# A change to a kernel

A Trainium2 kernel in raw Bass. Each change is traced through the code before it is run; then its result is given, and at the end why.

## The inputs

From the reference program:

~~~python
kernel_name = 'mk_adaln_d1_jaxref_r4_51b11c'
_drawn_inputs = setup_inputs
def setup_inputs(seed: int=0):
    np.random.seed(seed)
    _w = jnp.asarray
    def _L0_attn_setup():
        import jax, jax.numpy as jnp
        import numpy as np
        EMBED_DIM = 256
        NUM_HEADS = 16
        HEAD_DIM = EMBED_DIM // NUM_HEADS
        key = jax.random.key(seed)
        k1, k2, k3, k4 = jax.random.split(key, 4)
        B, S, D = (2, 512, EMBED_DIM)
        x = jax.random.normal(k1, (B, S, D), dtype=jnp.float32)
        xpos = jax.random.randint(k2, (B, S), 0, 512, dtype=jnp.int32)
        qkv_w = jax.random.normal(k3, (3 * D, D), dtype=jnp.float32) * D ** (-0.5)
        proj_w = jax.random.normal(k4, (D, D), dtype=jnp.float32) * D ** (-0.5)
        proj_b = jnp.zeros((D,), dtype=jnp.float32)
        return {'x': x, 'xpos': xpos, 'qkv_w': qkv_w, 'proj_w': proj_w, 'proj_b': proj_b}
    _L0_attn_in = _L0_attn_setup()
    def _L0_ffn_setup():
        import jax, jax.numpy as jnp
        import numpy as np
        B, T, D, H, R, N = (16, 256, 256, 64, 64, 8)
        key = jax.random.key(seed)
        ks = jax.random.split(key, 8)
        s = lambda k, shape, fan: jax.random.normal(k, shape, jnp.float32) / np.sqrt(fan)
        return {'x': jax.random.normal(ks[0], (B, T, D), jnp.float32), 'W_base': s(ks[1], (D, D), D), 'b_base': jnp.zeros((D,), jnp.float32), 'W_enc': s(ks[2], (N, D, H), D), 'b_enc': jnp.zeros((N, H), jnp.float32), 'W_dec': s(ks[3], (N, H, D), H), 'b_dec': jnp.zeros((N, D), jnp.float32), 'W_down': s(ks[4], (N, D, R), D), 'b_down': jnp.zeros((N, R), jnp.float32), 'W_up': s(ks[5], (N, R, D), R), 'b_up': jnp.zeros((N, D), jnp.float32), 'connected_idx': jnp.arange(N, dtype=jnp.int32)}
    _L0_ffn_in = _L0_ffn_setup()
    _L0_c = _w((lambda *s: np.random.randn(*s).astype(np.float32) * 0.05)(4, 256))
    _L0_wmod = _w((lambda *s: np.random.randn(*s).astype(np.float32) * 0.05)(256, 6 * 256) * 256 ** (-0.5))
    _d = {'L0_attn_x': _L0_attn_in['x'], 'L0_attn_xpos': _L0_attn_in['xpos'], 'L0_attn_qkv_w': _L0_attn_in['qkv_w'], 'L0_attn_proj_w': _L0_attn_in['proj_w'], 'L0_attn_proj_b': _L0_attn_in['proj_b'], 'L0_ffn_W_base': _L0_ffn_in['W_base'], 'L0_ffn_b_base': _L0_ffn_in['b_base'], 'L0_ffn_W_enc': _L0_ffn_in['W_enc'], 'L0_ffn_b_enc': _L0_ffn_in['b_enc'], 'L0_ffn_W_dec': _L0_ffn_in['W_dec'], 'L0_ffn_b_dec': _L0_ffn_in['b_dec'], 'L0_ffn_W_down': _L0_ffn_in['W_down'], 'L0_ffn_b_down': _L0_ffn_in['b_down'], 'L0_ffn_W_up': _L0_ffn_in['W_up'], 'L0_ffn_b_up': _L0_ffn_in['b_up'], 'L0_ffn_connected_idx': _L0_ffn_in['connected_idx'], 'L0_c': _L0_c, 'L0_wmod': _L0_wmod}
    _x0 = _d['L0_attn_x']
    _d['L0_attn_x'] = jax.random.normal(jax.random.fold_in(jax.random.key(seed), 1), (4, 1024, 256), dtype=_x0.dtype)
    del _x0
    return _d
def setup_inputs(seed=0):
    import zlib
    import numpy as np
    out = dict(_drawn_inputs(seed))
    spreads = {'L0_attn_proj_b': (0.0, 0.565),
     'L0_ffn_b_base': (0.0, 0.316),
     'L0_ffn_b_enc': (0.0, 0.1),
     'L0_ffn_b_dec': (0.0, 0.1),
     'L0_ffn_b_down': (0.0, 0.472),
     'L0_ffn_b_up': (0.0, 0.343)}
    factors = {'L0_attn_qkv_w': 2.818, 'L0_attn_proj_w': 2.766}
    for name, (base, spread) in spreads.items():
        noise = np.random.default_rng([zlib.crc32(name.encode()), seed]).standard_normal(out[name].shape)
        drawn = base * np.exp(spread * noise) if base else spread * noise
        out[name] = jnp.asarray(drawn.astype(out[name].dtype))
    for name, factor in factors.items():
        out[name] = (out[name] * factor).astype(out[name].dtype)
    return out
~~~

## The kernel

This version passes the check below. Parts that the changes do not touch are left out, as marked.

~~~python
from collections import Counter, deque
from contextlib import ExitStack
import concourse.bass as bass
from concourse import mybir
F = mybir.dt.float32
R = mybir.dt.float32r
I32 = mybir.dt.int32
U32 = mybir.dt.uint32
ACT = mybir.ActivationFunctionType
ALU = mybir.AluOpType
AX = mybir.AxisListType
NB, T, D = 4, 1024, 256
NH, HD = 16, 16
NE, H = 8, 64
QC = 48
QM = QC + 2
UB = 64
# ... lines 18 to 30 stand in the diff
LEAD = 48
MB, EB, XB = (0, 1, 2), (3, 4, 5), 6
SEQ = [(gi, c) for gi in range(4 * NB - 3) for c in range(2)]
SEQ += [(4 * NB - 3 + g, c) for c in range(2) for g in range(3)]
LAST = NB - 1
def plan():
    due = {}
    def at(u, *steps):
        due.setdefault(u, []).extend(steps)
# ... lines 40 to 44 left out
    for b in range(NB + 1):
        B = UB * b
        if b >= 1:
            q = b - 1
            halves = ((B - 23, (0, 1)), (B, (2, 3))) if q == LAST else ((B, (0, 1, 2, 3)),)
            for u, ks in halves:
# ... lines 51 to 63 stand in the diff
        if b < NB:
            u = B + (20 if b == LAST else 53)
            at(u, ("prep", b), ("wbload", b))
# ... lines 67 to 69 left out
            at(u + 2, ("prepb", b), ("wload", b), ("scale", b))
        if b + 1 < NB:
            for k in range(4):
# ... lines 73 to 78 stand in the diff
    kind, b, a = s[0], s[1], s[2:]
    if kind == "mturn":
# ... lines 81 to 85 left out
    if kind == "orec":
        return [(("oget", *s[1:]), 2)]
    if kind == "osum":
        return [(("orec", *s[1:]), 0.8)]
# ... lines 90 to 96 stand in the diff
        return [(("ln1turn", b, a[0] - 1), 0)] if a[0] else []
    if kind == "ln1s":
        return [(("ln1load", b, a[0]), 1)]
# ... lines 100 to 117 left out
    if kind == "proj":
        return [(("onorm", b, i, a[0] // 2), 0.7) for i in range(2)] + [(("addx", b, a[0]), 1)]
    if kind == "bn2":
        return [(("proj", b, a[0]), 0)]
# ... lines 122 to 147 stand in the diff
        return [(("select", b), 0)]
    if kind == "mid":
        return [(("fetch", b), 4)]
# ... lines 151 to 158 left out
def order():
# ... lines 160 to 275 left out
    credit, at, pv = 0.0, 0, 0
# ... lines 277 to 333 left out
    def now(*steps):
        for s in steps:
            if s not in done:
# ... lines 337 to 360 stand in the diff
    for k in (2, 3):
        fill(base[k], 0, 1)
    now(("mid", q, 0), ("mid", q, 1), *(("out", q, k) for k in range(4)))
    return out
class Steps:
    def __init__(self):
        self.list, self.nth, self.turn = order(), {}, {}
        kinds, uses, at = Counter(), Counter(), {}
        begun, unfinished, burst = False, set(), -1
        for n, s in enumerate(self.list):
            s, piece = s if isinstance(s[0], tuple) else (s, 0)
# ... lines 372 to 382 left out
            if s[0] == "E" and kinds["M"] == NM:
                bank = min(range(5), key=lambda x: at.get(x, -1))
            elif s[0] == "E":
                bank = min(EB, key=lambda x: at.get(x, -1))
                burst = n
            elif s[0] == "M":
                bank = s[1] % 5 if s[1] < LEAD else min(MB, key=lambda x: at.get(x, -1))
                burst = n
            elif s[0] in BANKED:
# ... lines 392 to 398 left out
                bank = min((i for i in free if i not in taken), key=lambda x: at.get(x, -1))
# ... lines 400 to 406 left out
class Link:
    def __init__(self, sem):
        self.sem, self.n = sem, 0
    def up(self):
        self.n += 1
        return self.sem, 1
    def now(self):
        return self.sem, self.n
# ... lines 415 to 417 left out
    def wait_ge(self, sem, n):
        if n > self.seen.get(id(sem), 0):
            self.seen[id(sem)] = n
            self.e.wait_ge(sem, n)
def adaln_block(nc, x, wqkvT, wpT, pb, wbase, bbase, wenc, benc, bencc, wdec, wdecT, bdecT,
                wdown, bdown, wup, bup, cidx, cT, wmod, consts, out):
    ctx = ExitStack()
    with ctx:
        def sb(name, shape, dt=F):
            return ctx.enter_context(nc.sbuf_tensor(name, shape, dt))
        def sem(name):
            return ctx.enter_context(nc.semaphore(name))
        pM = ctx.enter_context(nc.psum_tensor("pM", [128, 3, 512], F))
        pE = ctx.enter_context(nc.psum_tensor("pE", [128, 3, 512], F))
        pO = ctx.enter_context(nc.psum_tensor("pO", [128, 512], F))
# ... lines 433 to 439 stand in the diff
        P = sb("P", [128, 3, 4, 512])
        hi = sb("hi", [128, T], R)
        lo = sb("lo", [128, T], R)
        osb = sb("osb", [128, 512])
        AT = sb("AT", [128, 2, T])
        asum = sb("asum", [128, 512])
        orow = sb("orow", [128, 32])
        xin = sb("xin", [128, 2, D])
        h1T = sb("h1T", [128, 2, T])
        h2f = sb("h2f", [128, 2, 512])
# ... lines 450 to 457 stand in the diff
        wbh = sb("wbh", [128, 2, D], R)
        wbl = sb("wbl", [128, 2, D], R)
# ... lines 460 to 462 left out
        ww = sb("ww", [128, 4, 128])
        wdn = sb("wdn", [128, 2, H])
        wdh = sb("wdh", [128, 2, H], R)
# ... lines 466 to 478 stand in the diff
        sbc = sb("sbc", [128, 4])
        ones = sb("ones", [128, 8])
# ... lines 481 to 484 left out
        mv2 = sb("mv2", [128, 8, 2])
        rs2 = sb("rs2", [128, 2, 8])
        nh = sb("nh", [128, 8])
        mx = sb("mx", [128, 2, 16, 2])
# ... lines 489 to 512 stand in the diff
        sel = sb("sel", [1, 8, 8])
        selu = sb("selu", [1, 8], U32)
        seli = sb("seli", [1, 1], I32)
        ident = cst[:, 0:128]
# ... lines 517 to 528 stand in the diff
        out_tiles = out.rearrange("b (t p) d -> b p t d", p=128)
        wmod_c = wmod.rearrange("(c p) n -> p c n", p=128)
        S = Steps()
        nth, turn = S.nth, S.turn
        s_full = [sem(f"full{i}") for i in range(7)]
        s_free = [sem(f"free{i}") for i in range(7)]
        s_pv = sem("pv")
        s_sgexp, s_hi, s_osb, s_xsq = (sem(n) for n in ("sgexp", "hi", "osb", "xsq"))
        s_sg, s_ca, s_modT, s_gates, s_zero = (sem(n) for n in ("sg", "ca", "modT", "gates", "zero"))
        s_mv1, s_xn0, s_mxc, s_mv2, s_XL = (sem(n) for n in ("mv1", "xn0", "mxc", "mv2", "XL"))
# ... lines 539 to 544 stand in the diff
            sem(n) for n in ("hh", "hl", "hL", "wen", "wdn", "wdL"))
        s_wpg, s_wbg, s_x2, s_xone, s_wug, s_plink = (sem(n) for n in ("wpg", "wbg", "x2", "xone", "wug", "plink"))
        d_cst, d_cT, d_wmod0, d_wmod1, d_wqkv, d_kone, d_modd = (
            sem("d_" + n) for n in ("cst", "cT", "wmod0", "wmod1", "wqkv", "kone", "modd"))
        d_xin0 = [sem(f"d_xin{k}") for k in range(4)]
# ... lines 550 to 558 left out
        def bank(s):
            i = turn[s][0]
            return pM[:, i, :] if i < 3 else pE[:, i - 3, :] if i < 6 else pX[:, :]
# ... lines 562 to 564 left out
        def full(*s):
            i, n = turn[s]
            return s_full[i], n + 1
        def emptied(*s):
            i, n = turn[s]
            return s_free[i], n + 1
        def fills(s):
            return s_full[turn[s][0]], 1
        def empties(s):
            return s_free[turn[s][0]], 1
# ... lines 575 to 578 left out
        def operand(buf, gi, j, rows, sl):
            base = 64 * (j % 2)
# ... lines 581 to 597 left out
        def halves(gi):
            if gi == 1:
                return h2h[:, 0, :], h2h[:, 1, :]
# ... lines 601 to 606 stand in the diff
            return mm(o, xl, wh, False, stop)
# ... lines 608 to 611 left out
        def tensor(e):
            pe = Waits(e)
            def mm(o, lhsT, rhs, start=True, stop=True):
                return e.matmul(o, lhsT, rhs, start=start, stop=stop)
            for s in S.list:
                s, piece = step(s)
# ... lines 618 to 736 left out
                elif kind == "proj":
# ... lines 738 to 748 left out
                    if t == 1:
                        a.then_inc(*fills(s))
                elif kind == "xturn":
                    b, k = s[1:]
# ... lines 753 to 759 stand in the diff
                    c = piece
# ... lines 761 to 764 left out
                    sl = slice(128 * t, 128 * t + 128)
# ... lines 766 to 801 stand in the diff
                        pe.wait_ge(*split(b, k, c))
# ... lines 803 to 882 left out
        def scalar(e):
# ... lines 884 to 886 left out
            for s in S.list:
                s, piece = step(s)
                kind = s[0]
                last = piece == PIECES.get(kind, 1) - 1
                if kind == "E":
                    u, j = s[1:]
                    if u < 3:
# ... lines 894 to 899 stand in the diff
                    hq = s[1] // 8
# ... lines 901 to 903 left out
                    e.activation(osb[:, :], pO[:, :], ACT.Copy).then_inc(s_osb, 1)
                elif kind == "mturn":
                    hq = s[1]
                    if hq >= 2:
# ... lines 908 to 914 stand in the diff
                elif kind == "modmm":
                    j = s[1]
                    act.wait_ge(*full(*s))
                    e.activation(modr[:, 512 * j:512 * j + 512], bank(s)[0:NB, :], ACT.Copy).then_inc(*empties(s))
# ... lines 919 to 953 left out
                elif kind == "xturn":
                    b, k = s[1:]
                    c, th = k % 2, k // 2
                    if b:
                        act.wait_ge(*full("select", b - 1))
# ... lines 959 to 964 stand in the diff
                                 scale=modT2[:, 2 + c, b:b + 1],
                                 accum_out=xbar[:, c, th:th + 1]).then_inc(*empties(s))
                elif kind == "xhi" and not (s[1] == LAST and s[2] > 1):
                    b, k = s[1:]
                    c, th = k % 2, k // 2
# ... lines 970 to 975 stand in the diff
                        act.wait_ge(*emptied("xturn", b, 2 * th + c))
                        act.wait_ge(s_wbg, b + 1)
                        act.wait_ge(s_xsq, 4 * b + 2 * th + c)
                        e.activation(junkx[:, :], h2f[:, c, :], ACT.Square,
                                     accum_out=xsq[:, 2 * th + c:2 * th + c + 1]).then_inc(s_xsq, 1)
# ... lines 981 to 990 left out
        def vector(e):
# ... lines 992 to 1010 left out
            for s in S.list:
# ... lines 1012 to 1110 left out
                elif kind == "ln2s":
                    b, k = s[1:]
                    dve.wait_ge(*link.now())
                    for t in (2 * k, 2 * k + 1):
                        a = e.bn_aggr(mv2[:, t, :], st2[:, t, :])
                    a.then_inc(s_mv2, 1)
# ... lines 1117 to 1125 stand in the diff
                    dve.wait_ge(d_w[8], 16)
                    e.tensor_scalar(nbe[:, :], nbe[:, :], -1.0, None, ALU.mult).then_inc(s_nbe, 1)
                    dve.wait_ge(*full(*s))
                    e.tensor_copy(modT2[:, :, :].rearrange("p a b -> p (a b)"),
                                  bank(s)[:, 0:16]).then_inc(*empties(s))
                    dve.wait_ge(*emptied(*s))
                    e.engine_nop().then_inc(s_modT2, 1)
# ... lines 1133 to 1177 stand in the diff
                    dve.wait_ge(*full(*s))
                    e.tensor_tensor(sl, bank(s).rearrange("p (t n) -> p t n", t=2), sl,
# ... lines 1180 to 1192 stand in the diff
                elif s == ("xhi", LAST, 3):
                    dve.wait_ge(*full("out", LAST - 1, 3))
# ... lines 1195 to 1258 left out
                elif kind == "setupc":
# ... lines 1260 to 1264 left out
                    a.then_inc(*empties(s))
        def gpsimd(e):
            pool = Waits(e)
            link = Link(s_plink)
            e.memset(ones[:, :], 1.0)
# ... lines 1270 to 1275 stand in the diff
                if kind == "ln1s":
                    b, k = s[1:]
                    pool.wait_ge(s_mv1, nth[s])
                    e.tensor_scalar(rs1[:, k, 0, :], mv1[:, k, :, 1], EPS, None, ALU.add).then_inc(*link.up())
# ... lines 1280 to 1341 left out
                elif kind == "prepb":
# ... lines 1343 to 1352 left out
                    e.tensor_tensor(wbl[:, :, :], wbg, wbh[:, :, :].bitcast(F), ALU.subtract).then_inc(s_wbg, 1)
                elif kind == "wsplit":
                    c = s[1]
                    pool.wait_ge(d_w[6], 16)
                    e.tensor_copy(weh[:, c, :], wenc_s[:, c, :]).then_inc(*link.up())
# ... lines 1358 to 1363 stand in the diff
                    sl = slice(512 * th, 512 * th + 512)
                    if b:
                        pool.wait_ge(*full("out", b - 1, 3))
                    pool.wait_ge(s_hh, nth[s])
                    e.tensor_tensor(h2l[:, c, sl], h2f[:, c, :], h2h[:, c, sl].bitcast(F), ALU.subtract).then_inc(s_hl, 1)
                elif kind == "addx":
# ... lines 1370 to 1372 left out
                    for t in (2 * k, 2 * k + 1):
                        a = e.tensor_tensor(x2[:, t, :], x2[:, t, :], bc[:, 0, :], ALU.add)
                    a.then_inc(s_x2, 1)
# ... lines 1376 to 1385 stand in the diff
                    e.tensor_tensor(rs2[:, 1, t0:t0 + 2], rs2[:, 0, t0:t0 + 2], nh[:, 0:2],
# ... lines 1387 to 1398 stand in the diff
                    b = s[1]
                    pool.wait_ge(s_sbc, b + 1)
                    e.tensor_scalar(bc[:, 2, :], bc[:, 2, :], -2.0, None, ALU.mult).then_inc(*link.up())
# ... lines 1402 to 1420 left out
        def sync(e):
            sp = Waits(e)
# ... lines 1423 to 1432 left out
            for s in S.list:
# ... lines 1434 to 1460 left out
                elif kind == "oput":
# ... lines 1462 to 1464 left out
                    if gi > 1:
                        n = nth["oget", (gi - 2) // 4, gi % 4 // 2 ^ 1, c]
                        sp.wait_ge(d_orow, 16 * n)
                        sp.wait_ge(d_at, 16 * n)
                    e.dma_start(outs[c, gi % 2], osb[:, :]).then_inc(d_outs, 16)
                elif kind == "oget":
                    b, cc, half = s[1:]
# ... lines 1472 to 1478 stand in the diff
                    if nth[s] > 1:
                        sp.wait_ge(d_sums, 16 * (nth[s] - 1))
                        sp.wait_ge(d_at, 16 * (nth[s] - 1))
                    e.dma_start(orow[0:64 * n, :], heads[:, HD, :].rearrange("j (a r) -> j a r", a=16)).then_inc(d_orow, 16)
                    e.dma_start(AT[0:64 * n, cc, 512 * half:512 * half + 512], heads[:, 0:HD, :]).then_inc(d_at, 16)
# ... lines 1484 to 1496 stand in the diff
                    sp.wait_ge(s_xsq, 4 * b)
                    e.dma_start(wbg, wbase.rearrange("(c p) n -> p c n", p=128)).then_inc(d_wb, 16)
# ... lines 1499 to 1514 left out
                elif kind == "prep":
# ... lines 1516 to 1520 left out
                    if b:
                        sp.wait_ge(s_wug, b)
                    for k, o in enumerate((512, 768, 1024, 1280)):
                        e.dma_start(bc[:, k, :],
# ... lines 1525 to 1531 stand in the diff
                    if b:
                        sp.wait_ge(d_out[k], 16 * b)
                    else:
                        sp.wait_ge(*full("ln1turn", 0, k))
# ... lines 1536 to 1576 left out
    qk = wqkvT[:, :2 * D].reshape(D, 2, 4, 2, 2, HD).transpose(0, 2, 1, 4, 5, 3).reshape(D, 2 * D)
# ... lines 1578 to 1594 left out
~~~

## The check

Each version is built for the chip and then run in the instruction-level simulator with its race detector on. The run must end, and the outputs must be finite and agree with the reference within bounds. A version can fail by a data race, a semaphore race, a deadlock, NaN or inf, wrong values, a read of memory that it has not written, or a refusal by the build. The simulator fills memory that was never written with NaN and refuses most reads of bytes that still belong to an earlier tile. The race detector takes semaphore waits and drains, with what follows from them, as order. Queue order serves between TensorE's matmuls and transposes, except in the row-tile case below; on another engine it does not order a compute instruction's write after an earlier compute instruction's read, whatever the distance. It also counts as data races, when nothing orders them, two engines on one PSUM bank and 32-partition quadrant, reads included; two matmuls from different row tiles of one tiling mode into one bank and quadrant; and two Pool instructions in which different Q7 cores both read or both write the same 16 partitions, the cores being counted from each operand's start partition. A wait on an engine's compute instruction covers its earlier compute instructions. Most reads of SBUF or PSUM bytes last written under another tensor's name are refused, padding included.

## Change 1, to the kernel above

~~~diff
--- before.py
+++ after.py
@@ -18,13 +18,13 @@
 NU = UB * NB
 NM = 32 * 8 * NB
 EPS = 1e-5
-PIECES = {"qk": 2, "v": 2, "proj": 2, "enc": 2, "gram": 6, "half": 3, "base": 2, "mid": 2,
+PIECES = {"qk": 2, "v": 2, "proj": 2, "enc": 2, "half": 2, "base": 2, "mid": 2,
           "out": 2,
           "setupa": 2, "setupb": 4}
-BANKED = {"modmm", "modT", "modT2", "ln1turn", "qk", "v", "mturn", "oturn", "atturn", "proj", "xturn", "enc", "gram",
+BANKED = {"modmm", "modT", "modT2", "ln1turn", "qk", "v", "mturn", "oturn", "atturn", "proj", "xturn", "enc", "gsq",
           "half", "base", "select", "mid", "out", "setupa", "setupb", "setupq", "setupc"}
 SHORT = {"ln1turn", "mturn", "oturn", "atturn", "xturn", "select", "modT2"}
-QUIET = {"oput", "oget", "orec", "osum", "onorm", "wbload", "gates", "ln1load", "ln1s", "ln1n", "prep", "prepb", "xload", "addx", "bn2", "ln2s", "ln2n", "xsq", "xhi", "wsplit", "wload", "scale", "pick", "fetch"}
+QUIET = {"oput", "oget", "orec", "osum", "onorm", "wbload", "gates", "ln1load", "ln1s", "ln1n", "prep", "prepb", "xload", "addx", "bn2", "ln2s", "ln2n", "xsq", "xhi", "xsp", "ehi", "elo", "wsplit", "wload", "scale", "pick", "fetch"}
 BURST = 3
 SHARE = (1.2, 1.8, 1.8, 2.4)
 LIGHT = 66
@@ -51,13 +51,14 @@
                 for k in ks:
                     u += (2, 2, 1, 0)[q]
                     at(u, ("proj", q, k), ("bn2", q, k), ("ln2s", q, k), ("ln2n", q, k))
-                    at(u, ("xturn", q, k), ("xhi", q, k))
+                    at(u, ("xturn", q, k), ("xhi", q, k), ("xsp", q, k))
                 for th in sorted({k // 2 for k in ks}):
                     at(u, ("xsq", q, th))
                 for t in range(2 * ks[0], 2 * ks[-1] + 2):
-                    at(u + 1, ("enc", q, t))
-                for p in range(1 if q == LAST and not ks[0] else 4):
-                    at(u + 2, ("half", q, p, ks[0] // 2) if q == LAST else ("gram", q, p))
+                    at(u + 1, ("enc", q, t), ("ehi", q, t))
+                for th in sorted({k // 2 for k in ks}):
+                    if q < LAST or th:
+                        at(u + 2, *sums(q, th))
             at(B + 6, ("pick", q), ("select", q), ("fetch", q))
             for h in range(2):
                 at(B + 7, ("mid", q, h), ("out", q, 2 * h), ("out", q, 2 * h + 1))
@@ -73,6 +74,10 @@
                 at(B + 12, ("ln1load", b + 1, k), ("ln1s", b + 1, k), ("ln1n", b + 1, k), ("ln1turn", b + 1, k))
             at(B + 34 if b else B + 18, *(("v", b + 1, k) for k in range(4)))
     return due
+def sums(b, th):
+    return [("gsq", b, i, th) for i in range(2)] + [("half", b, p, th) for p in range(4)]
+def former(b, th):
+    return (b, 0) if th else (b - 1, 1)
 def before(s):
     if s == ("modT2",):
         return [(("gates", 8), 1)]
@@ -90,7 +95,7 @@
     if kind == "onorm":
         return [(("osum", *s[1:]), 1.2)]
     if kind == "wload":
-        return [(("gram", b - 1, 3), 1)] if b else []
+        return [(x, 1) for x in sums(b - 1, 1)] if b else []
     if kind == "scale":
         return [(("wload", b), 4), (("prep", b), 2)]
     if kind == "ln1load":
@@ -122,26 +127,35 @@
     if kind == "ln2s":
         return [(("bn2", b, a[0]), 0)]
     if kind == "ln2n":
-        return [(("ln2s", b, a[0]), 0 if b < LAST else 1)]
+        b_, th_ = former(b, a[0] // 2)
+        return [(("ln2s", b, a[0]), 0 if b < LAST else 1)] + (
+            [((kind_, b_, 2 * th_ + i), 0.7) for kind_ in ("xturn", "xsp") for i in range(2)] if b_ >= 0 else [])
     if kind == "xturn":
         return [(("ln2n", b, 2 * (a[0] // 2) + i), 1.5) for i in range(2)] + (
-            [(("xhi", b, a[0] - 2), 0), (("xsq", b, 0), 0)] if a[0] > 1 else [])
+            [(("xhi", b, a[0] - 2), 0), (("xsq", b, 0), 0)] if a[0] > 1 else []) + (
+            [(("ehi", *((b, 3) if a[0] > 1 else (b - 1, 7))), 0.7)] if b or a[0] > 1 else [])
     if kind == "xhi":
         return [(("xturn", b, a[0]), 0.7)]
     if kind == "wsplit":
         return []
+    if kind == "xsp":
+        b_, th_ = former(b, a[0] // 2)
+        return [(("ln2n", b, a[0]), 0.7)] + ([(x, 0) for x in sums(b_, th_)] if b_ >= 0 else [])
     if kind == "enc":
-        return [(("xhi", b, 2 * (a[0] // 4) + i), 1.5) for i in range(2)]
-    if kind == "gram":
-        return [(("enc", b, t), 1) for t in range(8)] + [(("scale", b), 1)]
-    if kind == "half":
-        return [(("enc", b, 4 * a[1] + t), 1) for t in range(4)] + [(("scale", b), 1)]
+        return [(("xhi", b, 2 * (a[0] // 4) + i), 1.5) for i in range(2)] + [(("xsq", b, a[0] // 4), 0.4)] + (
+            [(("ehi", b, a[0] - 2), 0.7)] if a[0] % 4 > 1 else [])
+    if kind == "ehi":
+        b_, th_ = former(b, a[0] // 4)
+        return [(("enc", b, a[0]), 0.5)] + ([(x, 0) for x in sums(b_, th_)] if b_ >= 0 else [])
+    if kind in ("gsq", "half"):
+        return [(("ehi", b, 4 * a[1] + t), 1) for t in range(4)] + [(("scale", b), 1)] + (
+            [(("xsp", b, 2 * a[1] + i), 1) for i in range(2)])
     if kind == "base":
         return [(("xhi", b, 2 * (a[0] // 2) + i), 1.5) for i in range(2)] + [(("prepb", b), 2)]
     if kind == "xsq":
         return [(("prepb", b), 0)] + [(("xturn", b, 2 * a[0] + c), 1) for c in range(2)]
     if kind == "pick":
-        return [(("xsq", b, th), 0) for th in range(2)] + [(("half", b, 3, 1) if b == LAST else ("gram", b, 3), 0)]
+        return [(("xsq", b, th), 0) for th in range(2)] + [(x, 0) for x in sums(b, 1)]
     if kind == "select":
         return [(("pick", b), 1)]
     if kind == "fetch":
@@ -337,24 +351,29 @@
                 out.extend([(s, p) for p in range(PIECES[s[0]])] if s[0] in PIECES else [s])
     def fill(s, *pieces):
         out.extend((s, p) for p in pieces)
-    half, base = [("half", q, p, 0) for p in range(4)], [("base", q, k) for k in range(4)]
-    now(half[0], ("onorm", q, 1, 1))
-    fill(half[1], 0)
+    first = [[("half", q, p, th) for p in range(4)] for th in range(2)]
+    base = [("base", q, k) for k in range(4)]
+    now(("onorm", q, 1, 1))
+    fill(first[0][0], 0)
     now(("oturn", NU // 8 - 1))
     out.extend([("projc", q, 2), ("projc", q, 3)])
     now(("atturn", q, 3))
-    fill(half[1], 1)
+    fill(first[0][0], 1)
     for k in (2, 3):
         now(("proj", q, k), ("bn2", q, k), ("ln2s", q, k))
     now(("ln2n", q, 2), ("ln2n", q, 3))
-    fill(half[1], 2)
-    fill(half[2], 0, 1, 2)
-    fill(half[3], 0)
+    now(*first[0][1:])
     now(("xturn", q, 2), ("xturn", q, 3), ("xhi", q, 2), ("xhi", q, 3))
-    fill(half[3], 1, 2)
-    fill(base[0], 0, 1)
-    now(("xsq", q, 1), *(("enc", q, t) for t in range(4, 8)))
-    now(*(("half", q, p, 1) for p in range(4)), ("pick", q))
+    now(("gsq", q, 0, 0), ("gsq", q, 1, 0))
+    fill(base[0], 0)
+    now(("xsq", q, 1), ("xsp", q, 2), ("xsp", q, 3))
+    now(("enc", q, 4), ("ehi", q, 4), ("enc", q, 5), ("ehi", q, 5), ("elo", q, 4), ("enc", q, 6), ("ehi", q, 6),
+        ("elo", q, 5), ("enc", q, 7), ("ehi", q, 7), ("elo", q, 6), ("elo", q, 7))
+    fill(base[0], 1)
+    for i in range(2):
+        for p in range(3):
+            fill(first[1][p], i)
+    now(("gsq", q, 0, 1), ("gsq", q, 1, 1), first[1][3], ("pick", q))
     fill(base[1], 0)
     now(("select", q), ("fetch", q))
     fill(base[1], 1)
@@ -433,7 +452,7 @@
         pX = ctx.enter_context(nc.psum_tensor("pX", [128, 512], F))
         modd = nc.dram_tensor("modd", [NB, 6 * D], F, kind="Internal").ap()
         outs = nc.dram_tensor("outs", [2, 2, 128, 512], F, kind="Internal").ap()
-        sums = nc.dram_tensor("sums", [8, 512], F, kind="Internal").ap()
+        wsum = nc.dram_tensor("wsum", [8, 512], F, kind="Internal").ap()
         QO = sb("QO", [128, 3, 2, T], R)
         KO = sb("KO", [128, 3, 2, T], R)
         V = sb("V", [128, 2, 8, NH, HD + 1])
@@ -450,8 +469,9 @@
         h2h = sb("h2h", [128, 2, T], R)
         h2l = sb("h2l", [128, 2, T], R)
         x2 = sb("x2", [128, 8, D])
-        X = sb("X", [128, 8, D + 2])
-        Hb = sb("Hb", [128, 8, 512])
+        Xr = sb("Xr", [128, 4, D])
+        Xs = sb("Xs", [128, 4, 2, D + 2], R)
+        Hs = sb("Hs", [128, 4, 4, 2, 128], R)
         mid = sb("mid", [128, 512])
         wqkv_s = sb("wqkv_s", [128, 2, 3 * D])
         wpg = sb("wpg", [128, 2, D])
@@ -466,13 +486,10 @@
         wdl = sb("wdl", [128, 2, H], R)
         bdn = sb("bdn", [H, 1])
         wug = sb("wug", [H + 1, D])
-        bbr = sb("bbr", [H + 1, D])
         bc = sb("bc", [128, 4, D])
         pbb = sb("pbb", [128, D])
         nbe = sb("nbe", [128, 512])
         cst = sb("cst", [128, 139])
-        cT_s = sb("cT_s", [128, 2, NB])
-        sg = sb("sg", [128, 3, 2 * NB])
         modT = sb("modT", [128, 4, NB])
         modT2 = sb("modT2", [128, 4, NB])
         wdc = sb("wdc", [128, 4])
@@ -489,24 +506,18 @@
         mxc = sb("mxc", [128, 16])
         mhl = sb("mhl", [128, 2, 32])
         mh = sb("mh", [128, 16], R)
-        mT = sb("mT", [32, 2, 128])
+        mT = sb("mT", [128, 2, 128])
         rec = sb("rec", [128, 4, 4])
         junk = sb("junk", [128, 258])
         junkx = sb("junkx", [128, 512])
-        accC = sb("accC", [128, 2, 4])
-        accA = sb("accA", [128, 2, 4])
+        acc = sb("acc", [128, 2, 3, 4])
         ps = sb("ps", [128, 4])
         pl8 = sb("pl8", [128, 4, 2])
         pl8a = sb("pl8a", [128, 4, 2])
         xsq = sb("xsq", [128, 4])
         xsq1 = sb("xsq1", [128, 1])
         xbar = sb("xbar", [128, 2, 2])
-        bT = sb("bT", [128, 2, 8])
         bTm = sb("bTm", [128, 2, 8])
-        bTq = sb("bTq", [128, 2, 8])
-        be = sb("be", [128, 4, 8])
-        bec = sb("bec", [128, 4])
-        bdT = sb("bdT", [128, 2, 8])
         trow = sb("trow", [1, 8])
         connf = sb("connf", [1, 8])
         conni = sb("conni", [1, 8], I32)
@@ -517,12 +528,19 @@
         bmask = cst[:, 128:130]
         iota8 = cst[0:1, 130:138]
         qscale = cst[:, 138:139]
-        wmod_s = Hb[:, 0:6, :].rearrange("p a b -> p (a b)").rearrange("p (c n) -> p c n", c=2)
-        wdT_s = Hb[:, 6:8, :]
-        gt = AT[0:NB, 0, :].rearrange("p (a b n) -> p a b n", a=2, b=2)
+        sg = junk[:, 0:6 * NB].rearrange("p (a b) -> p a b", a=3)
+        cT_s = junk[:, 32:32 + 2 * NB].rearrange("p (a b) -> p a b", a=2)
+        bT, bTq, bdT = (junk[:, 64 + 16 * i:80 + 16 * i].rearrange("p (a b) -> p a b", a=2) for i in range(3))
+        bec = junk[:, 112:116]
+        Pf = P[:, :, :, :].rearrange("p a b n -> p (a b n)")
+        wmod_s = Pf[:, 2048:5120].rearrange("p (c n) -> p c n", c=2)
+        wdT_s = Pf[:, 5120:6144].rearrange("p (c n) -> p c n", c=2)
+        gt = bc[0:NB, :, :].rearrange("p (a b) n -> p a b n", a=2)
+        be = asum[:, 0:32].rearrange("p (a b) -> p a b", a=4)
+        bbr = mT[:, :, :].rearrange("p a b -> p (a b)")
         Alast = xin[:, :, :].rearrange("p a b -> p (a b)").rearrange("p (t n) -> p t n", t=4)
-        modr = X[0:NB, :, :].rearrange("p a b -> p (a b)")
-        c8 = cT_s[:, :, :].rearrange("p a b -> p (a b)")
+        modr = AT[0:NB, :, :].rearrange("p a b -> p (a b)")
+        c8 = junk[:, 32:32 + 2 * NB]
         pf = P[0:2, 0, :, :].rearrange("p b n -> p (b n)")
         wenc_s, wbg = h2f, junkx[:, :].rearrange("p (c n) -> p c n", c=2)
         x_tiles = x.rearrange("b (t p) d -> b p t d", p=128)
@@ -539,6 +557,7 @@
         s_be, s_bT, s_nbe, s_pl, s_pick, s_idx, s_vlink = (
             sem(n) for n in ("be", "bT", "nbe", "pl", "pick", "idx", "vlink"))
         s_rsum, s_at = sem("rsum"), sem("at")
+        s_Hf, s_Hh, s_Hl, s_HL, s_Xh, s_Xl = (sem(n) for n in ("Hf", "Hh", "Hl", "HLd", "Xh", "Xl"))
         s_fill, s_rs1, s_xn, s_mhl, s_rs2, s_X = (sem(n) for n in ("fill", "rs1", "xn", "mhl", "rs2", "X"))
         s_modT2, s_sbc, s_wd = (sem(n) for n in ("modT2", "sbc", "wd"))
         s_hh, s_hl, s_hL, s_wen, s_wdn, s_wdL = (
@@ -601,6 +620,8 @@
             return hi, lo
         def split(b, k, c):
             return (s_hL, k - 1) if b == LAST and k > 1 else (s_hl, 4 * b + 2 * (k // 2) + c + 1)
+        def hidden(b, t):
+            return (s_HL, t - 3) if b == LAST and t > 3 else (s_Hl, nth["ehi", b, t])
         def thrice(mm, o, xh, xl, wh, wl, start, stop):
             mm(o, xh, wh, start, False)
             mm(o, xh, wl, False, False)
@@ -753,7 +774,7 @@
                     c, th = k % 2, k // 2
                     pe.wait_ge(*((s_XL, 2 * th + 2) if b == LAST else (s_X, 4 * b + 2 * th + 2)))
                     for t in range(4):
-                        a = e.transpose(o[:, 128 * t:128 * t + 128], X[:, 4 * th + t, 128 * c:128 * c + 128], ident)
+                        a = e.transpose(o[:, 128 * t:128 * t + 128], Xr[:, t, 128 * c:128 * c + 128], ident)
                     a.then_inc(*fills(s))
                 elif kind == "enc":
                     b, t = s[1:]
@@ -766,36 +787,26 @@
                     a = thrice(mm, o, h2h[:, c, sl], h2l[:, c, sl], weh[:, c, :], wel[:, c, :], c == 0, c == 1)
                     if c == 1:
                         a.then_inc(*fills(s))
-                elif kind == "gram":
-                    b, p = s[1:]
-                    if piece == 0:
-                        pe.wait_ge(s_xone, 1)
-                        for t in range(8):
-                            pe.wait_ge(*emptied("enc", b, t))
-                    hidden = [Hb[:, t, 128 * p:128 * p + 128] for t in range(8)]
-                    if piece < 4:
-                        for t in (2 * piece, 2 * piece + 1):
-                            mm(o[:, 0:D + 2], hidden[t], X[:, t, :], t == 0, t == 7)
-                    else:
-                        for t in range(4 * piece - 16, 4 * piece - 12):
-                            a = mm(o[:, D + 2:D + 130], hidden[t], hidden[t], t == 0, t == 7)
-                    if piece == 5:
-                        a.then_inc(*fills(s))
                 elif kind == "half":
                     b, p, th = s[1:]
                     if piece == 0:
                         pe.wait_ge(s_xone, 1)
-                    if piece < 2:
-                        for t in (2 * piece, 2 * piece + 1):
-                            pe.wait_ge(*emptied("enc", b, 4 * th + t))
-                    hidden = [Hb[:, 4 * th + t, 128 * p:128 * p + 128] for t in range(4)]
-                    if piece < 2:
-                        for t in (2 * piece, 2 * piece + 1):
-                            mm(o[:, 0:D + 2], hidden[t], X[:, 4 * th + t, :], t == 0, t == 3)
-                    else:
+                        for k in (2 * th, 2 * th + 1):
+                            pe.wait_ge(s_Xl, nth["xsp", b, k])
+                    for t in (2 * piece, 2 * piece + 1):
+                        pe.wait_ge(*hidden(b, 4 * th + t))
+                        a = thrice(mm, o[:, 0:D + 2], Hs[:, t, p, 0, :], Hs[:, t, p, 1, :], Xs[:, t, 0, :], Xs[:, t, 1, :],
+                                   t == 0, t == 3)
+                    if piece == 1:
+                        a.then_inc(*fills(s))
+                elif kind == "gsq":
+                    b, i, th = s[1:]
+                    for p in (2 * i, 2 * i + 1):
+                        r = o[:, 256 * (p % 2):256 * (p % 2) + 256]
                         for t in range(4):
-                            a = mm(o[:, D + 2:D + 130], hidden[t], hidden[t], t == 0, t == 3)
-                        a.then_inc(*fills(s))
+                            pe.wait_ge(*hidden(b, 4 * th + t))
+                            a = mm(r, Hs[:, t, p, 0, :], Hs[:, t, p, :, :].rearrange("p r n -> p (r n)"), t == 0, t == 3)
+                    a.then_inc(*fills(s))
                 elif kind == "base":
                     b, k = s[1:]
                     for c in range(2):
@@ -894,6 +905,9 @@
                         act.wait_ge(d_kone, 96)
                     else:
                         act.wait_ge(s_pv, u - 2)
+                    if u in (1, 2):
+                        for x in (("modmm", 1), ("modmm", 2), ("setupb",), ("setupc",)):
+                            act.wait_ge(*full(*x))
                     act.wait_ge(*full(*s))
                     e.activation(P[:, u % 3, j, :], bank(s), ACT.Exp).then_inc(*empties(s))
                 elif kind == "PV" and s[1] % 8 == 7:
@@ -908,7 +922,7 @@
                         for j in range(4):
                             act.wait_ge(d_m[hq % 2][j], 16 * (hq // 2))
                     act.wait_ge(*full(*s))
-                    e.activation(mT[:, hq % 2, :], bank(s)[0:32, 0:128], ACT.Copy).then_inc(*empties(s))
+                    e.activation(mT[0:32, hq % 2, :], bank(s)[0:32, 0:128], ACT.Copy).then_inc(*empties(s))
                 elif kind == "open":
                     act.wait_ge(d_cT, 16)
                     e.activation(sg[:, 0, :], c8, ACT.Exp, scale=-1.0).then_inc(s_sgexp, 1)
@@ -959,6 +973,8 @@
                     if nth[s] > 2:
                         act.wait_ge(s_hl, nth[s] - 2)
                     act.wait_ge(s_wen, 2)
+                    if b or th:
+                        act.wait_ge(s_Hl, nth["ehi", *((b, 3) if th else (b - 1, 7))])
                     act.wait_ge(s_modT2, 1)
                     act.wait_ge(*full(*s))
                     e.activation(h2f[:, c, :], bank(s), ACT.Identity, bias=modT2[:, c, b:b + 1],
@@ -970,6 +986,24 @@
                     act.wait_ge(*(full("out", b - 1, 3) if b else landed(1)))
                     act.wait_ge(*emptied("xturn", b, k))
                     e.activation(h2h[:, c, 512 * th:512 * th + 512], h2f[:, c, :], ACT.Copy).then_inc(s_hh, 1)
+                elif kind == "xsp":
+                    b, k = s[1:]
+                    b_, th_ = former(b, k // 2)
+                    if b_ >= 0:
+                        for x in sums(b_, th_):
+                            act.wait_ge(*full(*x))
+                    act.wait_ge(*((s_XL, k + 1) if b == LAST else (s_X, 4 * b + k + 1)))
+                    t0 = 2 * (k % 2)
+                    e.activation(Xs[:, t0:t0 + 2, 0, 0:D], Xr[:, t0:t0 + 2, :], ACT.Copy).then_inc(s_Xh, 1)
+                elif kind == "ehi":
+                    b, t = s[1:]
+                    b_, th_ = former(b, t // 4)
+                    if b_ >= 0:
+                        for x in sums(b_, th_):
+                            act.wait_ge(*full(*x))
+                    act.wait_ge(s_Hf, nth["enc", b, t])
+                    e.activation(Hs[:, t % 4, :, 0, :], h2f[:, t % 2, :].rearrange("p (a n) -> p a n", a=4),
+                                 ACT.Copy).then_inc(s_Hh, 1)
                 elif kind == "xsq":
                     b, th = s[1:]
                     for c in range(2):
@@ -1117,9 +1151,12 @@
                 elif kind == "ln2n" and s[1] == LAST:
                     b, k = s[1:]
                     dve.wait_ge(s_rs2, nth["ln2s", b, k])
-                    dve.wait_ge(*full("gram", b - 1, 3))
+                    b_, th_ = former(b, k // 2)
+                    for i in range(2):
+                        dve.wait_ge(*full("xturn", b_, 2 * th_ + i))
+                        dve.wait_ge(s_Xl, nth["xsp", b_, 2 * th_ + i])
                     for t in (2 * k, 2 * k + 1):
-                        a = e.tensor_scalar(X[:, t, 0:D], x2[:, t, :], mv2[:, t, 0:1], rs2[:, 1, t:t + 1],
+                        a = e.tensor_scalar(Xr[:, t % 4, :], x2[:, t, :], mv2[:, t, 0:1], rs2[:, 1, t:t + 1],
                                             ALU.subtract, ALU.mult)
                     a.then_inc(s_XL, 1)
                 elif kind == "modT2":
@@ -1133,45 +1170,67 @@
                 elif kind == "scale":
                     b = s[1]
                     dve.wait_ge(d_bc, 64 * (b + 1))
+                    for x in (("modmm", 2), ("setupb",), ("setupq",)):
+                        dve.wait_ge(*full(*x))
                     dve.wait_ge(*((d_wd, 16 * b) if b else (d_w[0], 16)))
                     for p in range(4):
                         e.tensor_tensor_reduce(junk[:, 0:D], wd[:, p, 0:D], bc[:, 1, :], 1.0, 0.0, ALU.mult, ALU.add,
                                                sbc[:, p:p + 1]).then_inc(*link.up())
                         dve.wait_ge(*link.now())
                     if b:
-                        dve.wait_ge(*emptied("gram", b - 1, 3))
+                        for x in sums(b - 1, 1):
+                            dve.wait_ge(*emptied(*x))
                     e.scalar_tensor_tensor(out=wd[:, :, D], in0=sbc[:, :], scalar=-2.0, in1=wdc[:, :], op0=ALU.mult,
                                            op1=ALU.add).then_inc(s_sbc, 1)
                 elif kind == "enc" and last:
                     b, t = s[1:]
                     dve.wait_ge(s_nbe, 1)
-                    dve.wait_ge(*full("setupc"))
-                    dve.wait_ge(*full("modmm", 2))
-                    if b:
-                        dve.wait_ge(*full("gram", b - 1, 3))
+                    if t % 4 < 2:
+                        dve.wait_ge(s_xsq, 4 * b + 2 * (t // 4) + t % 2 + 1)
+                        if not (b == LAST and t > 3):
+                            dve.wait_ge(s_hl, 4 * b + 2 * (t // 4) + t % 2 + 1)
+                    else:
+                        dve.wait_ge(*hidden(b, t - 2))
                     dve.wait_ge(*full(*s))
-                    e.tensor_tensor(Hb[:, t, :], bank(s), nbe[:, :], ALU.max).then_inc(*empties(s))
+                    e.tensor_tensor(h2f[:, t % 2, :], bank(s), nbe[:, :], ALU.max).then_inc(*empties(s))
+                    dve.wait_ge(*emptied(*s))
+                    e.engine_nop().then_inc(s_Hf, 1)
                     if (b, t) == (LAST, 7):
                         dve.wait_ge(*emptied(*s))
                         e.memset(nbe[H:H + 1, :], 1.0).then_inc(s_zero, 1)
-                elif kind in ("gram", "half") and last:
-                    b, p, th = s[1:] if kind == "half" else (*s[1:], 0)
+                elif kind == "half" and last:
+                    b, p, th = s[1:]
                     dve.wait_ge(s_wd, b + 1)
                     dve.wait_ge(*full(*s))
                     dve.wait_ge(*link.now())
                     e.tensor_tensor_reduce(junk[:, :], bank(s)[:, 0:D + 2], wd[:, p, :], 1.0, 0.0, ALU.mult, ALU.add,
-                                           accC[:, th, p:p + 1]).then_inc(*link.up())
-                    dve.wait_ge(*link.now())
-                    e.tensor_tensor_reduce(junk[:, 0:128], bank(s)[:, D + 2:D + 130], ww[:, p, :], 1.0, 0.0, ALU.mult,
-                                           ALU.add, accA[:, th, p:p + 1]).then_inc(*empties(s))
+                                           acc[:, th, 0, p:p + 1]).then_inc(*empties(s))
                     dve.wait_ge(*emptied(*s))
-                    if kind == "half" and (p, th) == (2, 1):
+                elif kind == "gsq":
+                    b, i, th = s[1:]
+                    if (b, i, th) == (LAST, 0, 1):
                         squares(b)
-                        e.tensor_tensor(ps[:, :], accC[:, 0, :], accA[:, 0, :], ALU.add).then_inc(*link.up())
+                        e.tensor_reduce(ps[:, :], acc[:, 0, :, :].rearrange("p s x -> p x s"), AX.X,
+                                        ALU.add).then_inc(*link.up())
                         dve.wait_ge(*link.now())
                         e.tensor_tensor(pl8a[:, :, :], ps[:, :].unsqueeze(2).to_broadcast([128, 4, 2]),
                                         bmask.unsqueeze(1).to_broadcast([128, 4, 2]), ALU.mult).then_inc(s_pick, 1)
                         dve.wait_ge(s_pick, 2 * b + 2)
+                    dve.wait_ge(*full("setupc"))
+                    dve.wait_ge(*full(*s))
+                    for p in (2 * i, 2 * i + 1):
+                        for r in range(2):
+                            dve.wait_ge(*link.now())
+                            n = 256 * (p % 2) + 128 * r
+                            a = e.tensor_tensor_reduce(junk[:, 0:128], bank(s)[:, n:n + 128], ww[:, p, :], r + 1.0, 0.0,
+                                                       ALU.mult, ALU.add, acc[:, th, 1 + r, p:p + 1])
+                            a.then_inc(*(empties(s) if p % 2 and r else link.up()))
+                    dve.wait_ge(*emptied(*s))
+                elif kind == "elo":
+                    b, t = s[1:]
+                    dve.wait_ge(s_Hh, nth["ehi", b, t])
+                    e.tensor_tensor(Hs[:, t % 4, :, 1, :], h2f[:, t % 2, :].rearrange("p (a n) -> p a n", a=4),
+                                    Hs[:, t % 4, :, 0, :].bitcast(F), ALU.subtract).then_inc(s_HL, 1)
                 elif kind == "base" and last:
                     b, k = s[1:]
                     sl = x2[:, 2 * k:2 * k + 2, :]
@@ -1180,13 +1239,14 @@
                                     ALU.add).then_inc(*empties(s))
                 elif kind == "pick":
                     b = s[1]
-                    th = int(b == LAST)
-                    dve.wait_ge(*(emptied("half", b, 3, 1) if b == LAST else emptied("gram", b, 3)))
+                    for x in sums(b, 1):
+                        dve.wait_ge(*emptied(*x))
                     if b == 0:
                         experts()
                     if b < LAST:
                         squares(b)
-                    e.tensor_tensor(ps[:, :], accC[:, th, :], accA[:, th, :], ALU.add).then_inc(*link.up())
+                    part = acc[:, 1, :, :] if b == LAST else acc[:, :, :, :].rearrange("p h s x -> p (h s) x")
+                    e.tensor_reduce(ps[:, :], part.rearrange("p s x -> p x s"), AX.X, ALU.add).then_inc(*link.up())
                     dve.wait_ge(*link.now())
                     e.tensor_tensor(pl8[:, :, :], ps[:, :].unsqueeze(2).to_broadcast([128, 4, 2]),
                                     bmask.unsqueeze(1).to_broadcast([128, 4, 2]), ALU.mult).then_inc(s_pick, 1)
@@ -1270,6 +1330,8 @@
             e.memset(nh[:, :], -0.5).then_inc(*link.up())
             e.memset(V[:, :, :, :, HD:], 1.0).then_inc(s_fill, 1)
             e.memset(pf, 1.0).then_inc(s_fill, 1)
+            e.memset(Xs[:, :, 1, D:], 0.0)
+            e.memset(Xs[:, :, 0, D:], 1.0).then_inc(s_xone, 1)
             for s in S.list:
                 s, piece = step(s)
                 kind = s[0]
@@ -1358,6 +1420,17 @@
                     pool.wait_ge(*link.now())
                     e.tensor_tensor(wel[:, c, :], wenc_s[:, c, :], weh[:, c, :].bitcast(F),
                                     ALU.subtract).then_inc(s_wen, 1)
+                elif kind == "xsp":
+                    b, k = s[1:]
+                    t0 = 2 * (k % 2)
+                    pool.wait_ge(s_Xh, nth[s])
+                    e.tensor_tensor(Xs[:, t0:t0 + 2, 1, 0:D], Xr[:, t0:t0 + 2, :], Xs[:, t0:t0 + 2, 0, 0:D].bitcast(F),
+                                    ALU.subtract).then_inc(s_Xl, 1)
+                elif kind == "ehi" and not (s[1] == LAST and s[2] > 3):
+                    b, t = s[1:]
+                    pool.wait_ge(s_Hh, nth[s])
+                    e.tensor_tensor(Hs[:, t % 4, :, 1, :], h2f[:, t % 2, :].rearrange("p (a n) -> p a n", a=4),
+                                    Hs[:, t % 4, :, 0, :].bitcast(F), ALU.subtract).then_inc(s_Hl, 1)
                 elif kind == "xhi" and not (s[1] == LAST and s[2] > 1):
                     b, k = s[1:]
                     c, th = k % 2, k // 2
@@ -1376,10 +1449,6 @@
                 elif kind == "ln2s":
                     b, k = s[1:]
                     t0 = 2 * k
-                    if nth[s] == 1:
-                        pool.wait_ge(d_modd, 16)
-                        pool.wait_ge(*full("modT"))
-                        e.memset(X[:, :, D:D + 2], 1.0).then_inc(s_xone, 1)
                     pool.wait_ge(s_mv2, nth[s])
                     e.tensor_scalar(rs2[:, 0, t0:t0 + 2], mv2[:, t0:t0 + 2, 1], EPS, None, ALU.add).then_inc(*link.up())
                     pool.wait_ge(*link.now())
@@ -1387,12 +1456,14 @@
                                     ALU.pow).then_inc(s_rs2, 1)
                 elif kind == "ln2n" and s[1] < LAST:
                     b, k = s[1:]
-                    if b:
-                        pool.wait_ge(*full("gram", b - 1, 3))
-                    pool.wait_ge(s_xone, 1)
+                    b_, th_ = former(b, k // 2)
+                    if b_ >= 0:
+                        for i in range(2):
+                            pool.wait_ge(*full("xturn", b_, 2 * th_ + i))
+                            pool.wait_ge(s_Xh, nth["xsp", b_, 2 * th_ + i])
                     pool.wait_ge(s_rs2, nth["ln2s", b, k])
                     for t in (2 * k, 2 * k + 1):
-                        a = e.tensor_scalar(X[:, t, 0:D], x2[:, t, :], mv2[:, t, 0:1], rs2[:, 1, t:t + 1],
+                        a = e.tensor_scalar(Xr[:, t % 4, :], x2[:, t, :], mv2[:, t, 0:1], rs2[:, 1, t:t + 1],
                                             ALU.subtract, ALU.mult)
                     a.then_inc(s_X, 1)
                 elif kind == "scale":
@@ -1472,7 +1543,8 @@
                     n = len(parts(*s[1:]))
                     for hq in parts(*s[1:]):
                         sp.wait_ge(d_outs, 16 * nth["oput", hq])
-                    sp.wait_ge(s_gates, 1)
+                    sp.wait_ge(d_modd, 16)
+                    sp.wait_ge(*full("modT2"))
                     if b:
                         sp.wait_ge(*full("proj", b - 1, 2 * half + 1))
                     heads = outs[half].rearrange("g (j r) n -> (g j) r n", j=4)[0:4 * n]
@@ -1484,13 +1556,14 @@
                 elif kind == "orec":
                     n = len(parts(*s[1:]))
                     sp.wait_ge(s_rsum, nth[s])
-                    e.dma_start(sums[0:4 * n, :].rearrange("j (a r) -> (j a) r", a=16), orow[0:64 * n, :]).then_inc(
+                    e.dma_start(wsum[0:4 * n, :].rearrange("j (a r) -> (j a) r", a=16), orow[0:64 * n, :]).then_inc(
                         d_sums, 16)
                 elif kind == "osum":
                     n = len(parts(*s[1:]))
                     sp.wait_ge(d_sums, 16 * nth[s])
                     sp.wait_ge(s_at, nth[s] - 1)
-                    e.dma_start(asum[0:64 * n, :], sums[0:4 * n, :].unsqueeze(1).to_broadcast(
+                    sp.wait_ge(*full("setupa"))
+                    e.dma_start(asum[0:64 * n, :], wsum[0:4 * n, :].unsqueeze(1).to_broadcast(
                         [4 * n, HD, 512])).then_inc(d_asum, 16)
                 elif kind == "wbload":
                     b = s[1]
@@ -1525,7 +1598,8 @@
                                     modd[b:b + 1, o:o + 256].to_broadcast([128, 256])).then_inc(d_bc, 16)
                 elif kind == "wload" and s[1]:
                     b = s[1]
-                    sp.wait_ge(*emptied("gram", b - 1, 3))
+                    for x in sums(b - 1, 1):
+                        sp.wait_ge(*emptied(*x))
                     e.dma_start(wd[:, :, 0:D], wdec.rearrange("(c p) n -> p c n", p=128)).then_inc(d_wd, 16)
                 elif kind == "xload":
                     b, k = s[1:]
~~~

### Trace

1. The hunks in order.
- PIECES, BANKED and QUIET: `gram` gives way to `half` (2 pieces) and `gsq`. New kinds are `xsp`, `ehi` and `elo`.
- `plan`: adds `xsp` after `xhi`, `ehi` with `enc`, and `sums(q, th)`.
- `sums`, `former`, `before`: new dependencies for wload, ln2n, xturn, xsp, enc, ehi, gsq/half and pick.
- Tail order: half, gsq, `enc`/`ehi`/`elo` and base are re-interleaved.
- The DRAM tensor `sums` becomes `wsum`.
- Buffers: `X` and `Hb` go; `Xr`, `Xs` and `Hs` come. `acc` replaces `accC`/`accA`. Small setup tensors become views of `junk`, `P`, `bc`, `asum`, `mT` and `AT`.
- Semaphores: `s_Hf, s_Hh, s_Hl, s_HL, s_Xh, s_Xl`.
- Tensor: xturn reads `Xr`; new half and gsq.
- Scalar: waits for E u=1,2; mT rows 0:32; an xturn wait; xsp and ehi.
- Vector: ln2n LAST, scale, enc, half, gsq, elo, pick.
- Pool: memsets of `Xs`, xsp, ehi, ln2n.
- Sync: oget, osum and wload waits.

2. Name clash. `sums` was a local tensor in `adaln_block`. It is now `wsum` at creation, in `orec` and in `osum`, so calls such as `sums(b_, th_)` reach the module function.

3. `h2f` reuse, first half of batch 0. ACT xturn writes `h2f[:, c, :]`. It is read by xhi and xsq (ACT) and by the Pool subtraction. DVE enc t=0 then overwrites slot 0 after `s_xsq >= 1` and `s_hl >= 1`; t=1 needs 2 and 2. For t=2, `hidden(0, 0)` waits for `s_Hl`, hence for Pool's read of slot 0. Pool waited for `s_Hh`, so ACT's read is also finished. Next, xturn(0,2) waits for `s_Hl` at `nth["ehi", 0, 3]`, which covers both slots. In batch b>0, th=0 uses `("ehi", b-1, 7)`. These are closed.

4. `h2f` at LAST, t=4..7. The `s_hl` wait is skipped there because DVE does the lower split. Is DVE's own read followed by an unordered DVE write? `split` makes PE wait for `s_hL` before enc(3,4), and DVE waits `full(*s)` on that matmul; besides, the tail lists gsq(3,0,0) between xhi(3,3) and enc(3,4), and its reductions on DVE wait for each other through `link`, so the read is ordered. The tail list gives enc4, enc5, elo4, enc6, elo5, enc7, elo6, elo7. enc6 needs `s_HL >= 1` and enc7 needs 2, both already issued. half(3,*,1) needs 1..4, and elo supplies 4. No cycle shows.

5. `Hs` slots. It has four t slots. ehi(b,4) waits for the `full` of all six `sums(b, 0)` steps, so PE has finished reading. PE waited `hidden`, so Pool's read of the high part is finished too. ehi(3,4) needs both gsq(3,*,0) and four half(3,*,0). The tail issues `now(*first[0][1:])` and gsq 0,1 before enc 4.

6. `Xs`. ACT writes the high part after `s_X`/`s_XL` and the former sums. Pool writes the low part after `s_Xh`. PE waits for `s_Xl` for both k. The extra columns are memset to 0 (low) and 1 (high), and `s_xone` sits on the second memset, whose completion covers the first. Width 258 fits a 512-column bank.

7. `Xr` on Pool, b<LAST. ln2n(b,2) writes slots 0,1. It waits for full xturn(b,0) and (b,1), and for `s_Xh`, which is ACT's signal. Pool's own xsp(b,0) reads those slots and signals `s_Xl`, which is not awaited here. Queue order does not order a write after a read on Pool. But ln2n also waits for `s_rs2` at `nth["ln2s", b, 2]`, a Pool increment that covers earlier Pool instructions. So the pair is ordered if xsp(b,0) is listed before ln2s(b,2). At b=2 the due times are u+1 for k=0 and u+3 for k=2, while xsp(b,0) is ready 0.7 after ln2n(b,0). The same holds for xsp(b,1) against ln2s(b,3), at u+2.7 against u+4. In batches 0 and 1 the spacing is 2. For k=0,1 of the next batch the old xsp is long past. The emitting loop is left out, so this order is probable and not proved. At LAST, DVE waits for `s_Xl` itself.

8. PSUM accumulation in gsq. Two regions, 0:256 and 256:512, share a bank. The loop finishes t=0..3 for p=2i before the start matmul of p=2i+1. That start clears the written-bits of the bank but not the data, and the first region gets no further matmul. half has one region per bank, and `thrice` starts only on its first product. This holds.

9. Arithmetic. The Gram matrix is hi·hi + hi·lo + lo·hi, with lo·lo dropped. gsq forms `[hi | lo]`, and DVE weighs them by `r + 1.0`, i.e. 1 and 2. The cross terms are transposes of each other, so their sums agree if `ww` is symmetric; its making in setupc is left out, but decoder products within an expert are symmetric. pick sums six rows of `acc` for b<LAST, and three plus the earlier `pl8a` for LAST.

10. DVE links in gsq. Four reductions write `junk[:, 0:128]`. Each waits `link.now()`; three give `link.up()`, the fourth `empties(s)`, which is awaited after. At (LAST,0,1) `ps` is read into `pl8a` and `s_pick >= 2b+2` is awaited before pick rewrites it.

11. wload waits for the emptied counts of all six sums(b-1,1). The DVE reads for th=0 are earlier in the same list, so they are covered.

12. Aliases. `wmod_s` lies at P columns 2048:5120 and `wdT_s` at 5120:6144, which are slots 1 and 2; `pf` is in slot 0. E u=1,2 wait for modmm 1,2, setupb and setupc. Could that be a cycle? It needs those steps listed after a PE step that depends on exp 1; their places are left out. `bbr` is now 128 rows of `mT`, while mturn writes rows 0:32. The uses of `bbr` are left out; a use of row H=64 would be disjoint. `be` in `asum` is guarded by `full("setupa")`, `modr` in `AT` by d_modd and modT2, and `junk` by the waits in scale. `gt` in `bc` rests on prep's unseen waits.

13. Space per partition. Removed: X 8256, Hb 16384, bbr 1024 and a few hundred bytes. Added: Xr 4096, Xs 8256, Hs 16384. Net growth is about 2.5 KiB, and the full total cannot be formed because declarations are left out.

14. Weighing. No printed line gives a certain fault. The riskiest new access is Pool's ln2n write of `Xr` after Pool's xsp read; the `s_rs2` wait closes it under the planned spacing. Next come the early E waits on setup steps. The forecast is a pass, with a data race as the main alternative.

Verdict before the run: it passes the check (chance of passing: 66 in 100).

### Result

The version was refused by the build.

~~~text
AssertionError: memset: ap has dtype dt.float32r, which MEMSET cannot write (the compiler back end fails NEFF generation with NCC_IXCG864, an ISA check); memset a float32 bitcast of the access pattern instead, ap.bitcast(dt.float32), which fills it with the constant's float32 bits (a float32r matmul truncates the low 12 mantissa bits of whatever the tile holds)
  line 1666, in kernel: adaln_block(nc, *args, out)
  line 1633, in adaln_block: block.gpsimd(gpsimd)
  line 1333, in gpsimd: e.memset(Xs[:, :, 1, D:], 0.0)
~~~

## Trying a fix

The build stops at `e.memset(Xs[:, :, 1, D:], 0.0)` in `gpsimd`: the operand is float32r, which MEMSET cannot write. The change set this off: the removed `X` was declared with the default `F`, and its memset of the columns from `D` was legal, while `Xs` is declared `R` so that `half` can multiply its parts. The next line, `e.memset(Xs[:, :, 0, D:], 1.0)`, has the same slip and would be refused next. A repair can leave `Xs` as it is and give both memsets a float32 view of the same bytes. The values 0.0 and 1.0 have zero low 12 mantissa bits, so the truncation that the message mentions alters neither. Declaring `Xs` as float32 would instead take the split operands away from the matmuls. The other printed memsets write `ones`, `nh`, `V`, `pf` and `nbe`; of these `ones`, `V`, `pf` and `nbe` are declared float32 in print, and `nh` too.

~~~diff
--- before.py
+++ after.py
@@ -1331,6 +1331,6 @@
             e.memset(V[:, :, :, :, HD:], 1.0).then_inc(s_fill, 1)
             e.memset(pf, 1.0).then_inc(s_fill, 1)
-            e.memset(Xs[:, :, 1, D:], 0.0)
-            e.memset(Xs[:, :, 0, D:], 1.0).then_inc(s_xone, 1)
+            e.memset(Xs[:, :, 1, D:].bitcast(F), 0.0)
+            e.memset(Xs[:, :, 0, D:].bitcast(F), 1.0).then_inc(s_xone, 1)
             for s in S.list:
                 s, piece = step(s)
~~~

Both memsets now name float32 operands over the same bytes, and `bitcast(F)` is already applied to sliced views such as `Hs[:, t % 4, :, 0, :]`. Widths, counts and `s_xone` stay. The refusal came before the engines' programs ran, so it may hide a race or a deadlock: the early waits of `E` on the setup steps and the new waits around `Xr`, `Hs` and the aliases are untested. A pass is somewhat likelier than not. Chance of passing: 62 in 100.

The patched version passed the check.

The run confirms that both float32 views build and that the rest of change 1 passes in the simulator; the patched version was not run on a chip. The patch cures the fault: the same bytes are filled, legally, and `Xs` stays float32r for the matmuls. It adds no wait and gives up no overlap or part of the change. No other printed memset has a float32r target.

## Why change 1 failed

MEMSET cannot write float32r. The rule comes from the message, and the declaration `Xs = sb("Xs", [128, 4, 2, D + 2], R)` with `R = mybir.dt.float32r` brings both new fills under it.

The version before was protected by the default dtype: `e.memset(X[:, :, D:D + 2], 1.0)` wrote into a tensor declared without `R`. Moving the ones column into the split operand changed the dtype under an otherwise ordinary memset.

On a chip. The build refuses this version, so no program exists and nothing reaches a chip.

The trace in hindsight. Step 6 missed it. It reached both memsets, gave their values as "0 (low) and 1 (high)", and otherwise checked the semaphore and the width of 258. It never set the calls beside the declaration of `Xs`, and step 1 listed `Xs` without its dtype.

The printed code gave a warning, though not the rule itself. Each memset printed for the version before the change has a float32 target: `ones`, `nh`, `V`, `pf`, `nbe` and `X`. Among printed lines the two new ones are the first into an `R` tensor. The new subtractions read the high parts through `.bitcast(F)`, which marks the dtype as something to watch.

Step 7 left an order on Pool as probable. The patched version keeps those lines unchanged, and its run met no race there. Step 14 said that no printed line gives a certain fault, yet the two memset lines, once the rule is known, are refused whatever the left-out lines hold. The data race that it named as the main alternative did not occur.

To carry over. When a change moves a constant column into a float32r tensor, check the dtype of every memset's access pattern: MEMSET cannot write float32r, so, as the message puts it, memset a float32 bitcast of the access pattern instead.
